# Nearest-neighbour graphs from point Gram matrices, then leaky-ReLU graph convolution layers

A Trainium2 kernel in raw Bass, and a series of changes to it. Each change is traced through the code, then its result is given.

For each of 4 batches the tensor engine accumulates the upper Gram blocks of the points in banks 0 to 3, with the 64 rows left over from the twelve point tiles split into high and low float32r parts and the last row added by the vector engine. The vector engine turns these into negative half distances, finds the top 8 per row and marks neighbours, while transposes on the tensor engine and copies on the scalar engine fill in the lower blocks and the adjacency `adj`. A software pipeline overlaps the Gram blocks of batch `before + 1` with the distances of batch `before`. Eight layers (four weight matrices, used twice) then compute a leaky ReLU, a weight product split into `y_hi` and `y_lo`, a product with `adj`, and an update of `state`. All order between engines and DMAs comes from explicit semaphores with counts that are constants or derived from batch, row or step numbers.

## The inputs

The reference program's inputs, by name, type and shape:

~~~text
x: float32 [4, 256, 512]
ctx_4096: float32 [4, 1601, 512]
fside_BxSxS_0: float32 [4, 256, 256]
~~~

## The kernel

This version passes the check below.

~~~python
import concourse.bass as bass
from concourse import mybir
from contextlib import ExitStack
def knn_blocks_kernel(nc: bass.Bass, x: bass.AP, ctx_4096: bass.AP, fside: bass.AP, out: bass.AP):
    fp32 = mybir.dt.float32
    fp32r = mybir.dt.float32r
    bf16 = mybir.dt.bfloat16
    ALU = mybir.AluOpType
    ACT = mybir.ActivationFunctionType
    P = 128
    B, C, N = x.shape
    POINT_DIM = ctx_4096.shape[1]
    BLOCKS = fside.shape[0]
    LAYERS = 2 * BLOCKS
    K = 8
    SLOPE = 0.01
    CH = C // P
    NB = N // P
    KT = POINT_DIM // P
    HALF = P // 2
    LAST = KT * P + HALF
    WARM_UP = 24
    TAKEN = -3.4028234663852886e38
    CHUNKS = [range(0, 4), range(4, 8), range(8, KT)]
    LOADS = [(0, 1, 0), (1, 1, 0), (2, 2, 0), (4, 4, 1), (8, 4, 2)]
    assert KT == 12 and LAST == POINT_DIM - 1 and NB == 4 and CH == 2 and K == 8
    es = ExitStack()
    with es:
        def sb(name, shape, dt):
            return es.enter_context(nc.sbuf_tensor(name, shape, dt))
        def sem(name):
            return es.enter_context(nc.semaphore(name))
        points = sb("points", [P, KT, N], fp32)
        rest = sb("rest", [P, N], fp32)
        hi_lo = sb("hi_lo", [P, N], fp32r)
        lo_hi = sb("lo_hi", [P, N], fp32r)
        last_row = sb("last_row", [P, B, N], fp32)
        last_col = sb("last_col", [P, B, NB], fp32)
        gram = sb("gram", [P, NB, N], fp32)
        dist = sb("dist", [P, NB, N], fp32)
        half_diag = sb("half_diag", [P, N], fp32)
        diag_hi = sb("diag_hi", [P, N], fp32r)
        diag_lo = sb("diag_lo", [P, N], fp32r)
        half_sq = sb("half_sq", [P, NB], fp32)
        top8 = sb("top8", [P, NB, K], fp32)
        marked = sb("marked", [P, NB, N], fp32)
        nbr = sb("nbr", [P, NB, N], bf16)
        adj = sb("adj", [P, B, NB, N], fp32r)
        ident = sb("ident", [P, P], fp32)
        ident_b = sb("ident_b", [P, P], bf16)
        ones = sb("ones", [P, P], fp32r)
        warm = sb("warm", [P, P], bf16)
        eye_wide = sb("eye_wide", [P, 2 * N - P], fp32)
        w_raw = sb("w_raw", [P, BLOCKS, CH, C], fp32)
        w_t = sb("w_t", [P, BLOCKS, CH, C], fp32)
        state = sb("state", [P, B, CH, N], fp32)
        relu = sb("relu", [P, B, CH, N], fp32)
        y_hi = sb("y_hi", [P, 2, NB, C], fp32r)
        y_lo = sb("y_lo", [P, 2, NB, C], fp32r)
        bank = [es.enter_context(nc.psum_tensor(f"bank{i}", [P, N], fp32)) for i in range(8)]
        SQ_BANK, LOW_BANKS, TR_BANKS = 4, (5, 4), (4, 5)
        Y_BANKS = ((0, 1), (2, 3))
        OUT_BANKS = ((6, 7), (4, 5))
        FIRST_OUT_BANKS = ((6, 7), (6, 7))
        points_in = [sem(f"points_in_{n}") for n in range(len(LOADS))]
        rest_in = sem("rest_in")
        last_in = sem("last_in")
        w_in = sem("w_in")
        x_in = [sem(f"x_in_{b}") for b in range(B)]
        stored = sem("stored")
        eye_zeroed = sem("eye_zeroed")
        consts_ready = sem("consts_ready")
        warm_ready = sem("warm_ready")
        last_col_ready = sem("last_col_ready")
        rest_hi_ready = sem("rest_hi_ready")
        rest_ready = sem("rest_ready")
        w_turned = sem("w_turned")
        w_ready = sem("w_ready")
        chunk_used = sem("chunk_used")
        gram_done = sem("gram_done")
        gram_ready = sem("gram_ready")
        diag_ready = sem("diag_ready")
        diag_hi_ready = sem("diag_hi_ready")
        diag_split = sem("diag_split")
        sq_row_ready = sem("sq_row_ready")
        dist_ready = sem("dist_ready")
        low_turned = sem("low_turned")
        low_copied = sem("low_copied")
        marked_ready = sem("marked_ready")
        nbr_ready = sem("nbr_ready")
        nbr_turned = sem("nbr_turned")
        adj_ready = sem("adj_ready")
        relu_ready = sem("relu_ready")
        y_done = sem("y_done")
        y_hi_ready = sem("y_hi_ready")
        y_lo_ready = sem("y_lo_ready")
        out_done = sem("out_done")
        state_ready = sem("state_ready")
        block = es.enter_context(nc.Block())
        @block.sync
        def _(sp):
            def load_points(b, n):
                first, tiles, _ = LOADS[n]
                src = ctx_4096[b, 0:KT * P, :].rearrange("(p t) c -> p t c", t=KT)
                sp.dma_start(points[:, first:first + tiles, :], src[:, first:first + tiles, :])\
                  .then_inc(points_in[n], 16)
            def load_rest(b):
                for half in range(2):
                    sp.dma_start(rest[half * HALF:(half + 1) * HALF, :], ctx_4096[b, KT * P:LAST, :])\
                      .then_inc(rest_in, 16)
            for n in range(len(LOADS)):
                load_points(0, n)
            load_rest(0)
            sp.dma_start(w_raw[:, :, :, :], fside.rearrange("l (h p) i -> p l h i", p=P)).then_inc(w_in, 16)
            sp.dma_start(last_row[:, :, :], ctx_4096[:, LAST, :].partition_broadcast(P)).then_inc(last_in, 16)
            for b in range(B):
                sp.dma_start(state[:, b, :, :], x[b, :, :].rearrange("(h p) n -> p h n", p=P)).then_inc(x_in[b], 16)
            with sp.Fori(1, B) as b:
                for n, (_, _, chunk) in enumerate(LOADS):
                    if chunk < 2:
                        sp.wait_ge(chunk_used, b * 2 - 1 + chunk)
                    else:
                        sp.wait_ge(gram_done, b * NB)
                    load_points(b, n)
                load_rest(b)
            for b in range(B):
                for h in range(CH):
                    sp.wait_ge(state_ready, 2 * (B * (LAYERS - 1) + b) + h + 1)
                    sp.dma_start(out[b, h * P:(h + 1) * P, :], state[:, b, h, :]).then_inc(stored, 16)
            sp.wait_ge(stored, 16 * B * CH)
        @block.gpsimd
        def _(pool):
            pool.memset(ones[:, :].bitcast(fp32), 1.0).then_inc(consts_ready, 1)
            pool.memset(ident[:, :], 0.0).then_inc(eye_zeroed, 1)
            pool.memset(ident_b[:, :], 0.0).then_inc(eye_zeroed, 1)
            pool.memset(eye_wide[:, :], 0.0).then_inc(eye_zeroed, 1)
            pool.wait_ge(eye_zeroed, 3)
            for tile in (ident[:, :], ident_b[:, :], eye_wide[:, N - P:N]):
                pool.affine_select(out=tile, in_=tile, compare_op=ALU.not_equal, fill=1.0, base=0,
                                   pattern=[[-1, P]], channel_multiplier=1).then_inc(consts_ready, 1)
        @block.tensor
        def _(pe):
            def gram_rows(b, chunk, i, first_batch=False):
                for t in CHUNKS[chunk]:
                    if i == 0:
                        for n, (first, _, _) in enumerate(LOADS):
                            if first == t:
                                pe.wait_ge(points_in[n], 16 * (b + 1))
                    if t == 0 and not first_batch:
                        pe.wait_ge(gram_ready, b * NB - NB + i + 1)
                    mm = nc.tensor.matmul(bank[i][:, 0:N - i * P], points[:, t, i * P:(i + 1) * P],
                                          points[:, t, i * P:N], start=(t == 0), stop=False)
                if chunk == 2:
                    if i == 0:
                        pe.wait_ge(rest_ready, 2 * (b + 1))
                    for moving in (hi_lo, lo_hi):
                        mm = nc.tensor.matmul(bank[i][:, 0:N - i * P], hi_lo[:, i * P:(i + 1) * P],
                                              moving[:, i * P:N], start=False, stop=(moving is lo_hi))
                    mm.then_inc(gram_done, 1)
                elif i == NB - 1:
                    mm.then_inc(chunk_used, 1)
            def turn_weights(l):
                if l >= 2:
                    pe.wait_ge(w_ready, l - 1)
                for ih in range(CH):
                    for oh in range(CH):
                        mm = nc.tensor.transpose(bank[6 + l % 2][:, ih * C + oh * P:ih * C + (oh + 1) * P],
                                                 w_raw[:, l, oh, ih * P:(ih + 1) * P], ident[:, :])
                mm.then_inc(w_turned, 1)
            def square_row(b):
                pe.wait_ge(diag_split, b + 1)
                nc.tensor.matmul(bank[SQ_BANK][:, :], ones[:, :], diag_hi[:, :], start=True, stop=False)
                nc.tensor.matmul(bank[SQ_BANK][:, :], ones[:, :], diag_lo[:, :],
                                 start=False, stop=True).then_inc(sq_row_ready, 1)
            def turn_distances(b):
                pe.wait_ge(dist_ready, (b + 1) * NB)
                for i, at in ((1, 0), (2, P)):
                    for j in range(i):
                        mm = nc.tensor.transpose(bank[LOW_BANKS[0]][:, at + j * P:at + (j + 1) * P],
                                                 dist[:, j, i * P:(i + 1) * P], ident[:, :])
                mm.then_inc(low_turned, 1)
                for j in range(NB - 1):
                    mm = nc.tensor.transpose(bank[LOW_BANKS[1]][:, j * P:(j + 1) * P],
                                             dist[:, j, (NB - 1) * P:N], ident[:, :])
                mm.then_inc(low_turned, 1)
            def turn_neighbours(b):
                pe.wait_ge(nbr_ready, (b + 1) * NB)
                for g in range(2):
                    pair = bank[TR_BANKS[g]][:, :].bitcast(bf16)
                    for jj in range(2):
                        for i in range(NB):
                            mm = nc.tensor.transpose(pair[:, jj * N + i * P:jj * N + (i + 1) * P],
                                                     nbr[:, i, (2 * g + jj) * P:(2 * g + jj + 1) * P], ident_b[:, :])
                    mm.then_inc(nbr_turned, 1)
            def y_step(s, w, b):
                pe.wait_ge(relu_ready, s + 1)
                for q in range(NB):
                    dst = bank[Y_BANKS[b % 2][q // 2]][:, (q % 2) * C:(q % 2 + 1) * C]
                    for h in range(CH):
                        mm = nc.tensor.matmul(dst, relu[:, b, h, q * P:(q + 1) * P], w_t[:, w, h, :],
                                              start=(h == 0), stop=(h == CH - 1))
                    if q % 2:
                        mm.then_inc(y_done, 1)
            def out_step(s, b, banks):
                for h in range(CH):
                    for q in range(NB):
                        if h == 0 and q % 2 == 0:
                            pe.wait_ge(y_lo_ready, 2 * s + q // 2 + 1)
                        for part in (y_hi, y_lo):
                            mm = nc.tensor.matmul(bank[banks[h]][:, :], part[:, b % 2, q, h * P:(h + 1) * P],
                                                  adj[:, b, q, :], start=(q == 0 and part is y_hi),
                                                  stop=(q == NB - 1 and part is y_lo))
                    mm.then_inc(out_done, 1)
            pe.wait_ge(warm_ready, 1)
            for _ in range(WARM_UP):
                nc.tensor.matmul(bank[7][:, 0:P], warm[:, :], warm[:, :], start=True, stop=True)
            pe.wait_ge(consts_ready, 4)
            for i in range(NB):
                gram_rows(0, 0, i, first_batch=True)
            for i in range(NB):
                gram_rows(0, 1, i, first_batch=True)
            pe.wait_ge(w_in, 16)
            turn_weights(0)
            turn_weights(1)
            gram_rows(0, 2, 0, first_batch=True)
            turn_weights(2)
            turn_weights(3)
            for i in range(1, NB):
                gram_rows(0, 2, i, first_batch=True)
            with pe.Fori(0, B - 1) as before:
                for i in range(2):
                    gram_rows(before + 1, 0, i)
                square_row(before)
                for i in range(2, NB):
                    gram_rows(before + 1, 0, i)
                turn_distances(before)
                for i in range(NB):
                    gram_rows(before + 1, 1, i)
                gram_rows(before + 1, 2, 0)
                turn_neighbours(before)
                for i in range(1, NB):
                    gram_rows(before + 1, 2, i)
                pe.wait_ge(adj_ready, 2 * before + 2)
            pe.wait_ge(w_ready, BLOCKS)
            pe.wait_ge(gram_ready, (B - 1) * NB + 2)
            y_step(0, 0, 0)
            square_row(B - 1)
            pe.wait_ge(gram_ready, B * NB)
            y_step(1, 0, 1)
            turn_distances(B - 1)
            out_step(0, 0, FIRST_OUT_BANKS[0])
            y_step(2, 0, 2)
            pe.wait_ge(state_ready, 2)
            out_step(1, 1, FIRST_OUT_BANKS[1])
            y_step(3, 0, 3)
            pe.wait_ge(state_ready, 4)
            out_step(2, 2, FIRST_OUT_BANKS[0])
            turn_neighbours(B - 1)
            with pe.Fori(1, LAYERS) as l:
                for b in range(B):
                    y_step(l * B + b, l % BLOCKS, b)
                    if b == 0:
                        pe.wait_ge(adj_ready, 2 * B)
                    pe.wait_ge(state_ready, 2 * (l * B + b) - 2 * 2)
                    out_step(l * B + b - 1, (b - 1) % B, OUT_BANKS[(b - 1) % 2])
            pe.wait_ge(state_ready, 2 * (LAYERS * B - 2))
            out_step(LAYERS * B - 1, B - 1, OUT_BANKS[1])
        @block.scalar
        def _(act):
            def rest_high(b, first_batch=False):
                act.wait_ge(rest_in, 32 * (b + 1))
                if not first_batch:
                    act.wait_ge(gram_done, b * NB)
                for half, tile in enumerate((hi_lo, lo_hi)):
                    at = slice(half * HALF, (half + 1) * HALF)
                    nc.scalar.copy(tile[at, :], rest[at, :]).then_inc(rest_hi_ready, 1)
            def copy_low(b):
                act.wait_ge(low_turned, 2 * b + 1)
                nc.scalar.copy(dist[:, 1, 0:P], bank[LOW_BANKS[0]][:, 0:P]).then_inc(low_copied, 1)
                nc.scalar.copy(dist[:, 2, 0:2 * P], bank[LOW_BANKS[0]][:, P:3 * P]).then_inc(low_copied, 1)
                act.wait_ge(low_turned, 2 * b + 2)
                nc.scalar.copy(dist[:, 3, 0:3 * P], bank[LOW_BANKS[1]][:, 0:3 * P]).then_inc(low_copied, 1)
            def copy_adj(b):
                for g in range(2):
                    act.wait_ge(nbr_turned, 2 * b + g + 1)
                    nc.scalar.copy(adj[:, b, 2 * g:2 * g + 2, :],
                                   bank[TR_BANKS[g]][:, :].bitcast(bf16).rearrange("p (j n) -> p j n", j=2))\
                        .then_inc(adj_ready, 1)
            def y_high(s, b):
                for g in range(2):
                    act.wait_ge(y_done, 2 * s + g + 1)
                    nc.scalar.copy(y_hi[:, b % 2, 2 * g:2 * g + 2, :],
                                   bank[Y_BANKS[b % 2][g]][:, :].rearrange("p (q o) -> p q o", q=2))\
                        .then_inc(y_hi_ready, 1)
            rest_high(0, first_batch=True)
            for l in range(BLOCKS):
                act.wait_ge(w_turned, l + 1)
                nc.scalar.copy(w_t[:, l, :, :], bank[6 + l % 2][:, :].rearrange("p (h o) -> p h o", h=CH))\
                    .then_inc(w_ready, 1)
            with act.Fori(0, B - 1) as b:
                rest_high(b + 1)
                copy_low(b)
                copy_adj(b)
            y_high(0, 0)
            y_high(1, 1)
            copy_low(B - 1)
            y_high(2, 2)
            y_high(3, 3)
            copy_adj(B - 1)
            with act.Fori(1, LAYERS) as l:
                for b in range(B):
                    y_high(l * B + b, b)
        @block.vector
        def _(dve):
            def make_relu(b):
                nc.vector.scalar_tensor_tensor(relu[:, b, :, :], state[:, b, :, :], SLOPE, state[:, b, :, :],
                                               op0=ALU.mult, op1=ALU.max).then_inc(relu_ready, 1)
            def last_columns():
                for b in range(B):
                    for i in range(NB):
                        nc.vector.scalar_tensor_tensor(marked[:, b, i * P:(i + 1) * P], last_row[:, b, i * P:(i + 1) * P], 1.0, ident[:, :],
                                                       op0=ALU.mult, op1=ALU.mult,
                                                       accum_out=last_col[:, b, i:i + 1]).then_inc(last_col_ready, 1)
            def rest_low(b):
                for half, (high, low) in enumerate(((hi_lo, lo_hi), (lo_hi, hi_lo))):
                    at = slice(half * HALF, (half + 1) * HALF)
                    dve.wait_ge(rest_hi_ready, 2 * b + half + 1)
                    nc.vector.tensor_tensor(low[at, :], rest[at, :], high[at, :].bitcast(fp32), ALU.subtract)\
                        .then_inc(rest_ready, 1)
            def gram_and_diagonals(b):
                for i in range(NB):
                    dve.wait_ge(gram_done, b * NB + i + 1)
                    nc.vector.scalar_tensor_tensor(gram[:, i, i * P:N], last_row[:, b, i * P:N], last_col[:, b, i:i + 1],
                                                   bank[i][:, 0:N - i * P], op0=ALU.mult, op1=ALU.add)\
                        .then_inc(gram_ready, 1)
                    dve.wait_ge(gram_ready, b * NB + i + 1)
                    nc.vector.scalar_tensor_tensor(half_diag[:, i * P:(i + 1) * P], gram[:, i, i * P:(i + 1) * P], -0.5,
                                                   ident[:, :], op0=ALU.mult, op1=ALU.mult,
                                                   accum_out=half_sq[:, i:i + 1]).then_inc(diag_ready, 1)
                dve.wait_ge(diag_ready, b * NB + NB)
                nc.vector.tensor_copy(diag_hi[:, :], half_diag[:, :]).then_inc(diag_hi_ready, 1)
                dve.wait_ge(diag_hi_ready, b + 1)
                nc.vector.tensor_tensor(diag_lo[:, :], half_diag[:, :], diag_hi[:, :].bitcast(fp32), ALU.subtract)\
                    .then_inc(diag_split, 1)
            def distances(b):
                dve.wait_ge(sq_row_ready, b + 1)
                for i in range(NB):
                    nc.vector.scalar_tensor_tensor(dist[:, i, i * P:N], bank[SQ_BANK][:, i * P:N], half_sq[:, i:i + 1],
                                                   gram[:, i, i * P:N], op0=ALU.add, op1=ALU.add)\
                        .then_inc(dist_ready, 1)
                dve.drain()
            def neighbours(b, i):
                nc.vector.max(top8[:, i, :], dist[:, i, :])
                dve.drain()
                nc.vector.match_replace(marked[:, i, :], top8[:, i, :], dist[:, i, :], TAKEN).then_inc(marked_ready, 1)
                if i < NB - 1:
                    dve.wait_ge(low_copied, b * (NB - 1) + i + 1)
                dve.wait_ge(marked_ready, b * NB + i + 1)
                nc.vector.scalar_tensor_tensor(nbr[:, i, :], marked[:, i, :], TAKEN,
                                               eye_wide[:, N - (i + 1) * P:2 * N - (i + 1) * P],
                                               op0=ALU.is_equal, op1=ALU.add).then_inc(nbr_ready, 1)
            def y_low(s, b):
                for g in range(2):
                    dve.wait_ge(y_hi_ready, 2 * s + g + 1)
                    nc.vector.tensor_tensor(y_lo[:, b % 2, 2 * g:2 * g + 2, :],
                                            bank[Y_BANKS[b % 2][g]][:, :].rearrange("p (q o) -> p q o", q=2),
                                            y_hi[:, b % 2, 2 * g:2 * g + 2, :].bitcast(fp32),
                                            ALU.subtract).then_inc(y_lo_ready, 1)
            def update(s, b, banks):
                for h in range(CH):
                    dve.wait_ge(out_done, 2 * s + h + 1)
                    nc.vector.scalar_tensor_tensor(state[:, b, h, :], bank[banks[h]][:, :], 1.0 / (K + 1),
                                                   state[:, b, h, :], op0=ALU.mult, op1=ALU.add)\
                        .then_inc(state_ready, 1)
            def update_and_relu(s, b, banks):
                update(s, b, banks)
                dve.wait_ge(state_ready, 2 * s + 2)
                make_relu(b)
            nc.vector.memset(warm[:, :], 1.0).then_inc(warm_ready, 1)
            rest_low(0)
            dve.wait_ge(consts_ready, 4)
            dve.wait_ge(last_in, 16)
            last_columns()
            for b in range(B):
                dve.wait_ge(x_in[b], 16)
                make_relu(b)
            dve.wait_ge(last_col_ready, B * NB)
            with dve.Fori(0, B - 1) as b:
                gram_and_diagonals(b)
                rest_low(b + 1)
                distances(b)
                for i in range(NB):
                    neighbours(b, i)
            gram_and_diagonals(B - 1)
            y_low(0, 0)
            distances(B - 1)
            y_low(1, 1)
            neighbours(B - 1, 0)
            neighbours(B - 1, 1)
            update_and_relu(0, 0, FIRST_OUT_BANKS[0])
            y_low(2, 2)
            neighbours(B - 1, 2)
            update_and_relu(1, 1, FIRST_OUT_BANKS[1])
            y_low(3, 3)
            neighbours(B - 1, 3)
            update_and_relu(2, 2, FIRST_OUT_BANKS[0])
            with dve.Fori(1, LAYERS) as l:
                for b in range(B):
                    y_low(l * B + b, b)
                    update_and_relu(l * B + b - 1, (b - 1) % B, OUT_BANKS[(b - 1) % 2])
            update(LAYERS * B - 1, B - 1, OUT_BANKS[1])
_INS = ['x', 'ctx_4096', 'fside_BxSxS_0']
_OUTS = [((4, 256, 512), 'float32')]
def kernel(**inputs):
    import numpy as _np
    import concourse.bacc as _bacc
    from concourse import mybir as _mybir
    from concourse.bass_utils import run_bass_kernel_spmd as _run
    nc = _bacc.Bacc("TRN2", target_bir_lowering=False, num_devices=1)
    arrays, args = {}, []
    for name in _INS:
        a = _np.ascontiguousarray(inputs[name])
        arrays[f"in_{name}_dram"] = a
        args.append(nc.dram_tensor(f"in_{name}_dram", a.shape, _mybir.dt.from_np(a.dtype), kind="ExternalInput").ap())
    for i, (shape, dtype) in enumerate(_OUTS):
        dt = _mybir.dt.from_np(_np.dtype(dtype))
        args.append(nc.dram_tensor(f"out_{i}_dram", shape, dt, kind="ExternalOutput").ap())
    knn_blocks_kernel(nc, *args)
    r = _run(nc, [arrays], core_ids=[0])
    return r.results[0]["out_0_dram"]
~~~

## The check

Each version is built for the chip and then run in the instruction-level simulator with its race detector on. The run must end, and the outputs must be finite and agree with the reference within bounds. A version can fail by a data race (a PSUM bank conflict among them), a semaphore race, a deadlock, NaN or inf, wrong values, a read of memory that it has not written, or a refusal by the build. The simulator fills memory that was never written with NaN and refuses most reads of bytes that still belong to an earlier tile.

## Change 1, to the kernel above

~~~diff
--- before.py
+++ after.py
@@ -19,7 +19,7 @@
     KT = POINT_DIM // P
     HALF = P // 2
     LAST = KT * P + HALF
-    WARM_UP = 24
+    WARM_UP = 7
     TAKEN = -3.4028234663852886e38
     CHUNKS = [range(0, 4), range(4, 8), range(8, KT)]
     LOADS = [(0, 1, 0), (1, 1, 0), (2, 2, 0), (4, 4, 1), (8, 4, 2)]
@@ -49,7 +49,7 @@
         ident = sb("ident", [P, P], fp32)
         ident_b = sb("ident_b", [P, P], bf16)
         ones = sb("ones", [P, P], fp32r)
-        warm = sb("warm", [P, P], bf16)
+        warm = sb("warm", [P, N], bf16)
         eye_wide = sb("eye_wide", [P, 2 * N - P], fp32)
         w_raw = sb("w_raw", [P, BLOCKS, CH, C], fp32)
         w_t = sb("w_t", [P, BLOCKS, CH, C], fp32)
@@ -122,7 +122,6 @@
                     else:
                         sp.wait_ge(gram_done, b * NB)
                     load_points(b, n)
-                load_rest(b)
             for b in range(B):
                 for h in range(CH):
                     sp.wait_ge(state_ready, 2 * (B * (LAYERS - 1) + b) + h + 1)
@@ -213,7 +212,7 @@
                     mm.then_inc(out_done, 1)
             pe.wait_ge(warm_ready, 1)
             for _ in range(WARM_UP):
-                nc.tensor.matmul(bank[7][:, 0:P], warm[:, :], warm[:, :], start=True, stop=True)
+                nc.tensor.matmul(bank[7][:, :], warm[:, 0:P], warm[:, :], start=True, stop=True)
             pe.wait_ge(consts_ready, 4)
             for i in range(NB):
                 gram_rows(0, 0, i, first_batch=True)
@@ -228,10 +227,9 @@
             for i in range(1, NB):
                 gram_rows(0, 2, i, first_batch=True)
             with pe.Fori(0, B - 1) as before:
-                for i in range(2):
-                    gram_rows(before + 1, 0, i)
+                gram_rows(before + 1, 0, 0)
                 square_row(before)
-                for i in range(2, NB):
+                for i in range(1, NB):
                     gram_rows(before + 1, 0, i)
                 turn_distances(before)
                 for i in range(NB):
~~~

The change runs 7 warm-up matmuls of N columns instead of 24 of P, drops `load_rest(b)` from the sync loop, and moves `square_row(before)` one row block earlier. Two things are to be checked: whether `square_row(before)` finds `bank[SQ_BANK]` free and its operands written at the new place, and whether `rest_in` reaches every count that `rest_high` waits for.

`square_row(before)` waits for `diag_split` at `before + 1`. The vector engine raises it at the end of `gram_and_diagonals(before)`, which needs `gram_done` at `before * 4 + 4`; the tensor engine issues all those rows before the trip. `SQ_BANK` is bank 4. Its last reader in an earlier trip is `copy_adj`, and `pe.wait_ge(adj_ready, 2 * before + 2)` closes that trip. The new place holds.

`rest_in` is raised only in `load_rest`, by two DMAs of 16 each. The one call left is `load_rest(0)`, so the count stops at 32. In the first trip of the scalar loop, `rest_high(b + 1)` runs `act.wait_ge(rest_in, 32 * (b + 1))` for batch 1, which asks for 64. The scalar engine stops there with `rest_hi_ready` at 2.

`rest_low(1)` asks for 3, so the vector engine never enters `distances(0)` and `dist_ready` stays 0. The tensor engine stops in `turn_distances(0)`, which asks for 4, with `chunk_used` at 3. The sync engine, in its second trip, asks for `chunk_used` at 4 before its fourth load. Every engine with work left is waiting.

Verdict: it deadlocks.

Result: the version deadlocked.

~~~text
DeadlockException: Deadlock detected!
simulate(): machine quiescent with 41 timeline(s) still parked — deadlock:
  core 0 I-1162: parked on SemWait { wait: SyncWait { sync_type: semaphore, id: 96, ant_name: Some("barrier_Pool_Activation_PE_DVE_SP_gather"), wait_mode: sem_ge_imm, wait_value: Some(4), wait_reg: None }, receive_overhead_ns: 8 }
  core 0 I-1168: parked on SemWait { wait: SyncWait { sync_type: semaphore, id: 121, ant_name: Some("chunk_used"), wait_mode: sem_ge_reg, wait_value: None, wait_reg: Some("SP_tmp_70") }, receive_overhead_ns: 0 }
  core 0 I-1182: parked on SemWait { wait: SyncWait { sync_type: semaphore, id: 105, ant_name: Some("rest_in"), wait_mode: sem_ge_reg, wait_value: None, wait_reg: Some("Activation_tmp_695") }, receive_overhead_ns: 4 }
[cut]
~~~

## Change 2, to the kernel above

~~~diff
--- before.py
+++ after.py
@@ -19,7 +19,6 @@
     KT = POINT_DIM // P
     HALF = P // 2
     LAST = KT * P + HALF
-    WARM_UP = 24
     TAKEN = -3.4028234663852886e38
     CHUNKS = [range(0, 4), range(4, 8), range(8, KT)]
     LOADS = [(0, 1, 0), (1, 1, 0), (2, 2, 0), (4, 4, 1), (8, 4, 2)]
@@ -49,7 +48,6 @@
         ident = sb("ident", [P, P], fp32)
         ident_b = sb("ident_b", [P, P], bf16)
         ones = sb("ones", [P, P], fp32r)
-        warm = sb("warm", [P, P], bf16)
         eye_wide = sb("eye_wide", [P, 2 * N - P], fp32)
         w_raw = sb("w_raw", [P, BLOCKS, CH, C], fp32)
         w_t = sb("w_t", [P, BLOCKS, CH, C], fp32)
@@ -70,7 +68,6 @@
         stored = sem("stored")
         eye_zeroed = sem("eye_zeroed")
         consts_ready = sem("consts_ready")
-        warm_ready = sem("warm_ready")
         last_col_ready = sem("last_col_ready")
         rest_hi_ready = sem("rest_hi_ready")
         rest_ready = sem("rest_ready")
@@ -122,7 +119,6 @@
                     else:
                         sp.wait_ge(gram_done, b * NB)
                     load_points(b, n)
-                load_rest(b)
             for b in range(B):
                 for h in range(CH):
                     sp.wait_ge(state_ready, 2 * (B * (LAYERS - 1) + b) + h + 1)
@@ -130,7 +126,7 @@
             sp.wait_ge(stored, 16 * B * CH)
         @block.gpsimd
         def _(pool):
-            pool.memset(ones[:, :].bitcast(fp32), 1.0).then_inc(consts_ready, 1)
+            pool.memset(ones[:, :], 1.0).then_inc(consts_ready, 1)
             pool.memset(ident[:, :], 0.0).then_inc(eye_zeroed, 1)
             pool.memset(ident_b[:, :], 0.0).then_inc(eye_zeroed, 1)
             pool.memset(eye_wide[:, :], 0.0).then_inc(eye_zeroed, 1)
@@ -211,14 +207,11 @@
                                                   adj[:, b, q, :], start=(q == 0 and part is y_hi),
                                                   stop=(q == NB - 1 and part is y_lo))
                     mm.then_inc(out_done, 1)
-            pe.wait_ge(warm_ready, 1)
-            for _ in range(WARM_UP):
-                nc.tensor.matmul(bank[7][:, 0:P], warm[:, :], warm[:, :], start=True, stop=True)
-            pe.wait_ge(consts_ready, 4)
             for i in range(NB):
                 gram_rows(0, 0, i, first_batch=True)
             for i in range(NB):
                 gram_rows(0, 1, i, first_batch=True)
+            pe.wait_ge(consts_ready, 4)
             pe.wait_ge(w_in, 16)
             turn_weights(0)
             turn_weights(1)
@@ -233,8 +226,9 @@
                 square_row(before)
                 for i in range(2, NB):
                     gram_rows(before + 1, 0, i)
+                gram_rows(before + 1, 1, 0)
                 turn_distances(before)
-                for i in range(NB):
+                for i in range(1, NB):
                     gram_rows(before + 1, 1, i)
                 gram_rows(before + 1, 2, 0)
                 turn_neighbours(before)
@@ -376,7 +370,6 @@
                 update(s, b, banks)
                 dve.wait_ge(state_ready, 2 * s + 2)
                 make_relu(b)
-            nc.vector.memset(warm[:, :], 1.0).then_inc(warm_ready, 1)
             rest_low(0)
             dve.wait_ge(consts_ready, 4)
             dve.wait_ge(last_in, 16)
~~~

The change removes the warm-up, memsets `ones` without its bitcast, drops `load_rest(b)` from the sync loop, delays the tensor engine's `consts_ready` wait, and moves one `gram_rows` call ahead of `turn_distances`. Two things are to be checked: whether `rest_in` reaches each count `rest_high` waits for, and whether the memset of `ones` is legal in its declared dtype.

`rest_in` is raised only by the two DMAs of `load_rest`, 16 each, and `load_rest(0)` is now the only call, so the count ends at 32. In the first trip of the scalar loop, `rest_high(b + 1)` runs `act.wait_ge(rest_in, 32 * (b + 1))` for batch 1, which asks for 64. The scalar engine could never pass it, and `rest_low(1)`, `distances(0)` and `turn_distances(0)` would stall behind it. This is a real fault, but it shows only when the kernel runs.

`ones = sb("ones", [P, P], fp32r)` declares the tile as float32r, and `pool.memset(ones[:, :], 1.0)` now hands the memset that dtype. A memset cannot write float32r. The line it replaces passed `ones[:, :].bitcast(fp32)`, a float32 view of the same bytes. The other three memsets write `ident` and `eye_wide` in fp32 and `ident_b` in bf16.

The faulty call is the first statement of the gpsimd block and is checked as the instruction is built. The build precedes any run, so the kernel is rejected at this line before the missing load can stall anything.

Verdict: the build refuses it.

Result: the version was refused by the build.

~~~text
AssertionError: memset: ap has dtype dt.float32r, which MEMSET cannot write (the compiler back end fails NEFF generation with NCC_IXCG864, an ISA check); memset a float32 bitcast of the access pattern instead, ap.bitcast(dt.float32), which fills it with the constant's float32 bits (a float32r matmul truncates the low 12 mantissa bits of whatever the tile holds)
  line 421, in kernel: knn_blocks_kernel(nc, *args)
  line 127, in knn_blocks_kernel: @block.gpsimd
  line 129, in _: pool.memset(ones[:, :], 1.0).then_inc(consts_ready, 1)
~~~

## Change 3, to the kernel above

~~~diff
--- before.py
+++ after.py
@@ -19,7 +19,6 @@
     KT = POINT_DIM // P
     HALF = P // 2
     LAST = KT * P + HALF
-    WARM_UP = 24
     TAKEN = -3.4028234663852886e38
     CHUNKS = [range(0, 4), range(4, 8), range(8, KT)]
     LOADS = [(0, 1, 0), (1, 1, 0), (2, 2, 0), (4, 4, 1), (8, 4, 2)]
@@ -49,7 +48,6 @@
         ident = sb("ident", [P, P], fp32)
         ident_b = sb("ident_b", [P, P], bf16)
         ones = sb("ones", [P, P], fp32r)
-        warm = sb("warm", [P, P], bf16)
         eye_wide = sb("eye_wide", [P, 2 * N - P], fp32)
         w_raw = sb("w_raw", [P, BLOCKS, CH, C], fp32)
         w_t = sb("w_t", [P, BLOCKS, CH, C], fp32)
@@ -70,7 +68,6 @@
         stored = sem("stored")
         eye_zeroed = sem("eye_zeroed")
         consts_ready = sem("consts_ready")
-        warm_ready = sem("warm_ready")
         last_col_ready = sem("last_col_ready")
         rest_hi_ready = sem("rest_hi_ready")
         rest_ready = sem("rest_ready")
@@ -211,14 +208,11 @@
                                                   adj[:, b, q, :], start=(q == 0 and part is y_hi),
                                                   stop=(q == NB - 1 and part is y_lo))
                     mm.then_inc(out_done, 1)
-            pe.wait_ge(warm_ready, 1)
-            for _ in range(WARM_UP):
-                nc.tensor.matmul(bank[7][:, 0:P], warm[:, :], warm[:, :], start=True, stop=True)
-            pe.wait_ge(consts_ready, 4)
             for i in range(NB):
                 gram_rows(0, 0, i, first_batch=True)
             for i in range(NB):
                 gram_rows(0, 1, i, first_batch=True)
+            pe.wait_ge(consts_ready, 4)
             pe.wait_ge(w_in, 16)
             turn_weights(0)
             turn_weights(1)
@@ -233,8 +227,9 @@
                 square_row(before)
                 for i in range(2, NB):
                     gram_rows(before + 1, 0, i)
+                gram_rows(before + 1, 1, 0)
                 turn_distances(before)
-                for i in range(NB):
+                for i in range(1, NB):
                     gram_rows(before + 1, 1, i)
                 gram_rows(before + 1, 2, 0)
                 turn_neighbours(before)
@@ -376,7 +371,6 @@
                 update(s, b, banks)
                 dve.wait_ge(state_ready, 2 * s + 2)
                 make_relu(b)
-            nc.vector.memset(warm[:, :], 1.0).then_inc(warm_ready, 1)
             rest_low(0)
             dve.wait_ge(consts_ready, 4)
             dve.wait_ge(last_in, 16)
~~~

The change removes the warm-up matmuls with `warm` and `warm_ready`, moves the tensor engine's `consts_ready` wait behind the first two gram chunks, and issues `gram_rows(before + 1, 1, 0)` before `turn_distances(before)`. Two things are to be checked: whether every tensor-engine read of `ident`, `ident_b` and `ones` follows the `consts_ready` wait, and whether the moved `gram_rows` can get its `points_in` count without a circular wait.

`consts_ready` receives 1 from the memset of `ones` and 3 from the `affine_select` calls on `ident`, `ident_b` and `eye_wide`, so 4 means all are complete. The calls now ahead of the wait are `gram_rows(0, 0, i, ...)` and `gram_rows(0, 1, i, ...)`, which read only `points` and write banks 0 to 3. The first read of `ident` is in `turn_weights(0)`, after the wait; `ones` in `square_row` and `ident_b` in `turn_neighbours` come later still. The first place holds.

`gram_rows(before + 1, 1, 0)` begins at t = 4 and waits for `points_in[3]` at `16 * (before + 2)`. The sync engine issues that load once `chunk_used` reaches `2 * before + 2`. Batches 0 to `before` have each raised it twice ahead of this trip, so nothing behind `turn_distances(before)` is needed.

The moved call continues the sum in bank 0 after `gram_rows(before + 1, 0, 0)`. `square_row` and `turn_distances` write only banks 4 and 5, so they leave that sum alone. `chunk_used` is still raised only at row 3.

Verdict: it passes the check.

Result: the version passed the check.

## Change 4, to the kernel above

~~~diff
--- before.py
+++ after.py
@@ -19,7 +19,7 @@
     KT = POINT_DIM // P
     HALF = P // 2
     LAST = KT * P + HALF
-    WARM_UP = 24
+    WARM_UP = 7
     TAKEN = -3.4028234663852886e38
     CHUNKS = [range(0, 4), range(4, 8), range(8, KT)]
     LOADS = [(0, 1, 0), (1, 1, 0), (2, 2, 0), (4, 4, 1), (8, 4, 2)]
@@ -49,7 +49,7 @@
         ident = sb("ident", [P, P], fp32)
         ident_b = sb("ident_b", [P, P], bf16)
         ones = sb("ones", [P, P], fp32r)
-        warm = sb("warm", [P, P], bf16)
+        warm = sb("warm", [P, N], bf16)
         eye_wide = sb("eye_wide", [P, 2 * N - P], fp32)
         w_raw = sb("w_raw", [P, BLOCKS, CH, C], fp32)
         w_t = sb("w_t", [P, BLOCKS, CH, C], fp32)
@@ -213,7 +213,7 @@
                     mm.then_inc(out_done, 1)
             pe.wait_ge(warm_ready, 1)
             for _ in range(WARM_UP):
-                nc.tensor.matmul(bank[7][:, 0:P], warm[:, :], warm[:, :], start=True, stop=True)
+                nc.tensor.matmul(bank[7][:, :], warm[:, 0:P], warm[:, :], start=True, stop=True)
             pe.wait_ge(consts_ready, 4)
             for i in range(NB):
                 gram_rows(0, 0, i, first_batch=True)
@@ -228,10 +228,9 @@
             for i in range(1, NB):
                 gram_rows(0, 2, i, first_batch=True)
             with pe.Fori(0, B - 1) as before:
-                for i in range(2):
-                    gram_rows(before + 1, 0, i)
+                gram_rows(before + 1, 0, 0)
                 square_row(before)
-                for i in range(2, NB):
+                for i in range(1, NB):
                     gram_rows(before + 1, 0, i)
                 turn_distances(before)
                 for i in range(NB):
~~~

The change widens `warm` to N columns, runs 7 warm-up matmuls over all of `bank[7]`, and issues `square_row(before)` after one `gram_rows` call instead of two. Two things are to be checked: whether the wider matmuls read only initialised `warm` and stay within one bank, and whether `diag_split` can be reached and `bank[SQ_BANK]` is free where `square_row` now stands.

`nc.vector.memset(warm[:, :], 1.0)` fills all 512 columns of the widened tile, and the tensor engine waits for `warm_ready` at 1 before the first warm-up. `warm[:, 0:P]` gives 128 output partitions and `warm[:, :]` gives 512 columns; 512 fp32 values are 2048 bytes, exactly one bank. All 7 matmuls use `start=True`, and the four transposes of `turn_weights(1)` later overwrite every column of `bank[7]` before the scalar engine reads it. The first place holds.

`diag_split` at `before + 1` comes from `gram_and_diagonals(before)`, which needs `gram_done` up to `before * 4 + 4`. All those rows precede the trip. The one call ahead, `gram_rows(before + 1, 0, 0)`, needs `gram_ready` at `before * 4 + 1`, raised in the same vector routine, and points that are loaded once `chunk_used` reaches `2 * before + 1`.

Bank 4 was last read by `copy_adj` of the preceding trip, which that trip's final `adj_ready` wait covers; in the first trip it is unused. `distances` reads the new row, and `turn_distances` waits for `dist_ready` before writing bank 4 again.

Verdict: it passes the check.

Result: the version passed the check.

## Change 5, on top of change 4

~~~diff
--- before.py
+++ after.py
@@ -115,14 +115,15 @@
             sp.dma_start(last_row[:, :, :], ctx_4096[:, LAST, :].partition_broadcast(P)).then_inc(last_in, 16)
             for b in range(B):
                 sp.dma_start(state[:, b, :, :], x[b, :, :].rearrange("(h p) n -> p h n", p=P)).then_inc(x_in[b], 16)
-            with sp.Fori(1, B) as b:
+            with sp.Fori(0, B - 1) as before:
+                sp.wait_ge(rest_ready, before * 2 + 2)
+                load_rest(before + 1)
                 for n, (_, _, chunk) in enumerate(LOADS):
                     if chunk < 2:
-                        sp.wait_ge(chunk_used, b * 2 - 1 + chunk)
+                        sp.wait_ge(chunk_used, before * 2 + 1 + chunk)
                     else:
-                        sp.wait_ge(gram_done, b * NB)
-                    load_points(b, n)
-                load_rest(b)
+                        sp.wait_ge(gram_done, before * NB + NB)
+                    load_points(before + 1, n)
             for b in range(B):
                 for h in range(CH):
                     sp.wait_ge(state_ready, 2 * (B * (LAYERS - 1) + b) + h + 1)
~~~

The change moves `load_rest` to the front of the sync loop behind a new wait on `rest_ready`, and renumbers the loop from the preceding batch. Two things are to be checked: whether `rest_ready` at `before * 2 + 2` means that both `rest_high` and `rest_low` have finished reading `rest`, and whether the new wait ahead of `load_points` can always be met without a circular wait.

`load_rest(before + 1)` overwrites `rest`, which is read by the scalar copies in `rest_high` and the vector subtractions in `rest_low`. `rest_low(before)` raises `rest_ready` once per half, so `before * 2 + 2` means both subtractions of that batch are complete. Each of them waited for `rest_hi_ready` at `2 * b + half + 1`, so both scalar copies are complete too. The tensor engine reads `hi_lo` and `lo_hi`, never `rest`. The buffer is free.

For `before` = 0, `rest_low(0)` needs only `load_rest(0)` and `rest_high(0, first_batch=True)`, both ahead of the loops. Later, `rest_low(before)` runs in vector trip `before - 1`. It needs `gram_done` at `before * 4` and `rest_in` at `32 * (before + 1)`. The first comes from rows of batch `before - 1`, whose loads belong to sync trip `before - 2` or the prologue; the second comes from `load_rest(before)` in sync trip `before - 1`. Nothing in sync trip `before` feeds its own first wait.

With `b` equal to `before + 1`, the `chunk_used` and `gram_done` thresholds are the values they were, so the loads of `points` keep their order.

Verdict: it passes the check.

Result: the version passed the check.

## Change 6, on top of change 3

~~~diff
--- before.py
+++ after.py
@@ -58,8 +58,12 @@
         bank = [es.enter_context(nc.psum_tensor(f"bank{i}", [P, N], fp32)) for i in range(8)]
         SQ_BANK, LOW_BANKS, TR_BANKS = 4, (5, 4), (4, 5)
         Y_BANKS = ((0, 1), (2, 3))
-        OUT_BANKS = ((6, 7), (4, 5))
-        FIRST_OUT_BANKS = ((6, 7), (6, 7))
+        ALL = slice(0, N)
+        EVEN_OUT = ((0, ALL, 6), (1, ALL, 7))
+        ODD_OUT = ((0, ALL, 4), (1, ALL, 5))
+        OUT = (EVEN_OUT, ODD_OUT)
+        FIRST_OUT = (EVEN_OUT, EVEN_OUT)
+        LAST_OUT = ((0, ALL, 4), (1, slice(0, N // 2), 5), (1, slice(N // 2, N), 0))
         points_in = [sem(f"points_in_{n}") for n in range(len(LOADS))]
         rest_in = sem("rest_in")
         last_in = sem("last_in")
@@ -120,11 +124,11 @@
                         sp.wait_ge(gram_done, b * NB)
                     load_points(b, n)
                 load_rest(b)
-            for b in range(B):
-                for h in range(CH):
-                    sp.wait_ge(state_ready, 2 * (B * (LAYERS - 1) + b) + h + 1)
-                    sp.dma_start(out[b, h * P:(h + 1) * P, :], state[:, b, h, :]).then_inc(stored, 16)
-            sp.wait_ge(stored, 16 * B * CH)
+            stores = [(b, *piece) for b in range(B) for piece in (OUT[b % 2] if b < B - 1 else LAST_OUT)]
+            for n, (b, h, cols, _) in enumerate(stores):
+                sp.wait_ge(state_ready, 2 * B * (LAYERS - 1) + n + 1)
+                sp.dma_start(out[b, h * P:(h + 1) * P, cols], state[:, b, h, cols]).then_inc(stored, 16)
+            sp.wait_ge(stored, 16 * len(stores))
         @block.gpsimd
         def _(pool):
             pool.memset(ones[:, :].bitcast(fp32), 1.0).then_inc(consts_ready, 1)
@@ -165,10 +169,9 @@
                                                  w_raw[:, l, oh, ih * P:(ih + 1) * P], ident[:, :])
                 mm.then_inc(w_turned, 1)
             def square_row(b):
-                pe.wait_ge(diag_split, b + 1)
-                nc.tensor.matmul(bank[SQ_BANK][:, :], ones[:, :], diag_hi[:, :], start=True, stop=False)
-                nc.tensor.matmul(bank[SQ_BANK][:, :], ones[:, :], diag_lo[:, :],
-                                 start=False, stop=True).then_inc(sq_row_ready, 1)
+                pe.wait_ge(diag_ready, (b + 1) * NB)
+                nc.tensor.matmul(bank[SQ_BANK][:, :], ones[:, :], half_diag[:, :],
+                                 start=True, stop=True).then_inc(sq_row_ready, 1)
             def turn_distances(b):
                 pe.wait_ge(dist_ready, (b + 1) * NB)
                 for i, at in ((1, 0), (2, P)):
@@ -208,6 +211,7 @@
                                                   adj[:, b, q, :], start=(q == 0 and part is y_hi),
                                                   stop=(q == NB - 1 and part is y_lo))
                     mm.then_inc(out_done, 1)
+            pe.wait_ge(consts_ready, 4)
             for i in range(NB):
                 gram_rows(0, 0, i, first_batch=True)
             for i in range(NB):
@@ -243,13 +247,13 @@
             pe.wait_ge(gram_ready, B * NB)
             y_step(1, 0, 1)
             turn_distances(B - 1)
-            out_step(0, 0, FIRST_OUT_BANKS[0])
+            out_step(0, 0, FIRST_OUT[0])
             y_step(2, 0, 2)
             pe.wait_ge(state_ready, 2)
-            out_step(1, 1, FIRST_OUT_BANKS[1])
+            out_step(1, 1, FIRST_OUT[1])
             y_step(3, 0, 3)
             pe.wait_ge(state_ready, 4)
-            out_step(2, 2, FIRST_OUT_BANKS[0])
+            out_step(2, 2, FIRST_OUT[0])
             turn_neighbours(B - 1)
             with pe.Fori(1, LAYERS) as l:
                 for b in range(B):
@@ -257,9 +261,9 @@
                     if b == 0:
                         pe.wait_ge(adj_ready, 2 * B)
                     pe.wait_ge(state_ready, 2 * (l * B + b) - 2 * 2)
-                    out_step(l * B + b - 1, (b - 1) % B, OUT_BANKS[(b - 1) % 2])
+                    out_step(l * B + b - 1, (b - 1) % B, OUT[(b - 1) % 2])
             pe.wait_ge(state_ready, 2 * (LAYERS * B - 2))
-            out_step(LAYERS * B - 1, B - 1, OUT_BANKS[1])
+            out_step(LAYERS * B - 1, B - 1, LAST_OUT)
         @block.scalar
         def _(act):
             def rest_high(b, first_batch=False):
@@ -361,14 +365,14 @@
                                             bank[Y_BANKS[b % 2][g]][:, :].rearrange("p (q o) -> p q o", q=2),
                                             y_hi[:, b % 2, 2 * g:2 * g + 2, :].bitcast(fp32),
                                             ALU.subtract).then_inc(y_lo_ready, 1)
-            def update(s, b, banks):
-                for h in range(CH):
-                    dve.wait_ge(out_done, 2 * s + h + 1)
-                    nc.vector.scalar_tensor_tensor(state[:, b, h, :], bank[banks[h]][:, :], 1.0 / (K + 1),
-                                                   state[:, b, h, :], op0=ALU.mult, op1=ALU.add)\
+            def update(s, b, pieces):
+                for n, (h, cols, at) in enumerate(pieces):
+                    dve.wait_ge(out_done, 2 * s + n + 1)
+                    nc.vector.scalar_tensor_tensor(state[:, b, h, cols], bank[at][:, cols], 1.0 / (K + 1),
+                                                   state[:, b, h, cols], op0=ALU.mult, op1=ALU.add)\
                         .then_inc(state_ready, 1)
-            def update_and_relu(s, b, banks):
-                update(s, b, banks)
+            def update_and_relu(s, b, pieces):
+                update(s, b, pieces)
                 dve.wait_ge(state_ready, 2 * s + 2)
                 make_relu(b)
             rest_low(0)
@@ -391,18 +395,18 @@
             y_low(1, 1)
             neighbours(B - 1, 0)
             neighbours(B - 1, 1)
-            update_and_relu(0, 0, FIRST_OUT_BANKS[0])
+            update_and_relu(0, 0, FIRST_OUT[0])
             y_low(2, 2)
             neighbours(B - 1, 2)
-            update_and_relu(1, 1, FIRST_OUT_BANKS[1])
+            update_and_relu(1, 1, FIRST_OUT[1])
             y_low(3, 3)
             neighbours(B - 1, 3)
-            update_and_relu(2, 2, FIRST_OUT_BANKS[0])
+            update_and_relu(2, 2, FIRST_OUT[0])
             with dve.Fori(1, LAYERS) as l:
                 for b in range(B):
                     y_low(l * B + b, b)
-                    update_and_relu(l * B + b - 1, (b - 1) % B, OUT_BANKS[(b - 1) % 2])
-            update(LAYERS * B - 1, B - 1, OUT_BANKS[1])
+                    update_and_relu(l * B + b - 1, (b - 1) % B, OUT[(b - 1) % 2])
+            update(LAYERS * B - 1, B - 1, LAST_OUT)
 _INS = ['x', 'ctx_4096', 'fside_BxSxS_0']
 _OUTS = [((4, 256, 512), 'float32')]
 def kernel(**inputs):
~~~

The change describes outputs as (half, columns, bank) pieces, splits the last output in three, multiplies `half_diag` directly in `square_row`, and adds a second `consts_ready` wait before the first `gram_rows`. Two things are to be checked: whether `out_step` picks banks and raises `out_done` as the piece tuples and `update` require, and whether `ones` and `half_diag` have dtypes that one matmul accepts.

`FIRST_OUT` and `LAST_OUT` hold tuples such as `(0, ALL, 6)`, yet `out_step(s, b, banks)` still loops over `h` and indexes `bank[banks[h]]`. `banks[h]` is now a tuple, and `bank` is a Python list, which a tuple cannot index. The loop also raises `out_done` only `CH` = 2 times, while `update` with `LAST_OUT` waits for three counts, 63 to 65. Both are faults, but the first call, `out_step(0, 0, FIRST_OUT[0])`, stands after the `pe.Fori(0, B - 1)` loop.

`square_row(before)` is built inside that loop, so it is met first. Its matmul takes `ones[:, :]`, declared `fp32r`, as the stationary operand and `half_diag[:, :]`, declared `fp32`, as the moving one. A matmul with a float32 or float32r input needs the same dtype on both sides. The version it starts from paired `ones` with `diag_hi` and `diag_lo`, all float32r; `points` and the pair `relu` and `w_t` are float32 on both sides.

The `diag_ready` wait at `(b + 1) * NB` does order `half_diag` after its writer, but order does not settle the dtypes. The build stops at this matmul.

Verdict: the build refuses it.

Result: the version was refused by the build.

~~~text
AssertionError: matmul: lhsT has dtype dt.float32r and rhs dt.float32; when either input is float32 or float32r both must have the same dtype (the compiler back end fails NEFF generation with NCC_IBIR034 "Mixing of 32-bit and non-32-bit Matmult inputs not supported"); tensor_copy one operand into a tile of the other's dtype
  line 426, in kernel: knn_blocks_kernel(nc, *args)
  line 142, in knn_blocks_kernel: @block.tensor
  line 231, in _: square_row(before)
  line 173, in square_row: nc.tensor.matmul(bank[SQ_BANK][:, :], ones[:, :], half_diag[:, :],
~~~

## Change 7, on top of change 3

~~~diff
--- before.py
+++ after.py
@@ -58,8 +58,12 @@
         bank = [es.enter_context(nc.psum_tensor(f"bank{i}", [P, N], fp32)) for i in range(8)]
         SQ_BANK, LOW_BANKS, TR_BANKS = 4, (5, 4), (4, 5)
         Y_BANKS = ((0, 1), (2, 3))
-        OUT_BANKS = ((6, 7), (4, 5))
-        FIRST_OUT_BANKS = ((6, 7), (6, 7))
+        ALL = slice(0, N)
+        EVEN_OUT = ((0, ALL, 6), (1, ALL, 7))
+        ODD_OUT = ((0, ALL, 4), (1, ALL, 5))
+        OUT = (EVEN_OUT, ODD_OUT)
+        FIRST_OUT = (EVEN_OUT, EVEN_OUT)
+        LAST_OUT = ((0, ALL, 4), (1, slice(0, N // 2), 5), (1, slice(N // 2, N), 0))
         points_in = [sem(f"points_in_{n}") for n in range(len(LOADS))]
         rest_in = sem("rest_in")
         last_in = sem("last_in")
@@ -120,11 +124,11 @@
                         sp.wait_ge(gram_done, b * NB)
                     load_points(b, n)
                 load_rest(b)
-            for b in range(B):
-                for h in range(CH):
-                    sp.wait_ge(state_ready, 2 * (B * (LAYERS - 1) + b) + h + 1)
-                    sp.dma_start(out[b, h * P:(h + 1) * P, :], state[:, b, h, :]).then_inc(stored, 16)
-            sp.wait_ge(stored, 16 * B * CH)
+            stores = [(b, *piece) for b in range(B) for piece in (OUT[b % 2] if b < B - 1 else LAST_OUT)]
+            for n, (b, h, cols, _) in enumerate(stores):
+                sp.wait_ge(state_ready, 2 * B * (LAYERS - 1) + n + 1)
+                sp.dma_start(out[b, h * P:(h + 1) * P, cols], state[:, b, h, cols]).then_inc(stored, 16)
+            sp.wait_ge(stored, 16 * len(stores))
         @block.gpsimd
         def _(pool):
             pool.memset(ones[:, :].bitcast(fp32), 1.0).then_inc(consts_ready, 1)
@@ -198,14 +202,14 @@
                                               start=(h == 0), stop=(h == CH - 1))
                     if q % 2:
                         mm.then_inc(y_done, 1)
-            def out_step(s, b, banks):
-                for h in range(CH):
+            def out_step(s, b, pieces):
+                for n, (h, cols, to) in enumerate(pieces):
                     for q in range(NB):
-                        if h == 0 and q % 2 == 0:
+                        if n == 0 and q % 2 == 0:
                             pe.wait_ge(y_lo_ready, 2 * s + q // 2 + 1)
                         for part in (y_hi, y_lo):
-                            mm = nc.tensor.matmul(bank[banks[h]][:, :], part[:, b % 2, q, h * P:(h + 1) * P],
-                                                  adj[:, b, q, :], start=(q == 0 and part is y_hi),
+                            mm = nc.tensor.matmul(bank[to][:, cols], part[:, b % 2, q, h * P:(h + 1) * P],
+                                                  adj[:, b, q, cols], start=(q == 0 and part is y_hi),
                                                   stop=(q == NB - 1 and part is y_lo))
                     mm.then_inc(out_done, 1)
             for i in range(NB):
@@ -243,13 +247,13 @@
             pe.wait_ge(gram_ready, B * NB)
             y_step(1, 0, 1)
             turn_distances(B - 1)
-            out_step(0, 0, FIRST_OUT_BANKS[0])
+            out_step(0, 0, FIRST_OUT[0])
             y_step(2, 0, 2)
             pe.wait_ge(state_ready, 2)
-            out_step(1, 1, FIRST_OUT_BANKS[1])
+            out_step(1, 1, FIRST_OUT[1])
             y_step(3, 0, 3)
             pe.wait_ge(state_ready, 4)
-            out_step(2, 2, FIRST_OUT_BANKS[0])
+            out_step(2, 2, FIRST_OUT[0])
             turn_neighbours(B - 1)
             with pe.Fori(1, LAYERS) as l:
                 for b in range(B):
@@ -257,9 +261,9 @@
                     if b == 0:
                         pe.wait_ge(adj_ready, 2 * B)
                     pe.wait_ge(state_ready, 2 * (l * B + b) - 2 * 2)
-                    out_step(l * B + b - 1, (b - 1) % B, OUT_BANKS[(b - 1) % 2])
+                    out_step(l * B + b - 1, (b - 1) % B, OUT[(b - 1) % 2])
             pe.wait_ge(state_ready, 2 * (LAYERS * B - 2))
-            out_step(LAYERS * B - 1, B - 1, OUT_BANKS[1])
+            out_step(LAYERS * B - 1, B - 1, LAST_OUT)
         @block.scalar
         def _(act):
             def rest_high(b, first_batch=False):
@@ -361,14 +365,14 @@
                                             bank[Y_BANKS[b % 2][g]][:, :].rearrange("p (q o) -> p q o", q=2),
                                             y_hi[:, b % 2, 2 * g:2 * g + 2, :].bitcast(fp32),
                                             ALU.subtract).then_inc(y_lo_ready, 1)
-            def update(s, b, banks):
-                for h in range(CH):
-                    dve.wait_ge(out_done, 2 * s + h + 1)
-                    nc.vector.scalar_tensor_tensor(state[:, b, h, :], bank[banks[h]][:, :], 1.0 / (K + 1),
-                                                   state[:, b, h, :], op0=ALU.mult, op1=ALU.add)\
+            def update(s, b, pieces):
+                for n, (h, cols, at) in enumerate(pieces):
+                    dve.wait_ge(out_done, 2 * s + n + 1)
+                    nc.vector.scalar_tensor_tensor(state[:, b, h, cols], bank[at][:, cols], 1.0 / (K + 1),
+                                                   state[:, b, h, cols], op0=ALU.mult, op1=ALU.add)\
                         .then_inc(state_ready, 1)
-            def update_and_relu(s, b, banks):
-                update(s, b, banks)
+            def update_and_relu(s, b, pieces):
+                update(s, b, pieces)
                 dve.wait_ge(state_ready, 2 * s + 2)
                 make_relu(b)
             rest_low(0)
@@ -391,18 +395,18 @@
             y_low(1, 1)
             neighbours(B - 1, 0)
             neighbours(B - 1, 1)
-            update_and_relu(0, 0, FIRST_OUT_BANKS[0])
+            update_and_relu(0, 0, FIRST_OUT[0])
             y_low(2, 2)
             neighbours(B - 1, 2)
-            update_and_relu(1, 1, FIRST_OUT_BANKS[1])
+            update_and_relu(1, 1, FIRST_OUT[1])
             y_low(3, 3)
             neighbours(B - 1, 3)
-            update_and_relu(2, 2, FIRST_OUT_BANKS[0])
+            update_and_relu(2, 2, FIRST_OUT[0])
             with dve.Fori(1, LAYERS) as l:
                 for b in range(B):
                     y_low(l * B + b, b)
-                    update_and_relu(l * B + b - 1, (b - 1) % B, OUT_BANKS[(b - 1) % 2])
-            update(LAYERS * B - 1, B - 1, OUT_BANKS[1])
+                    update_and_relu(l * B + b - 1, (b - 1) % B, OUT[(b - 1) % 2])
+            update(LAYERS * B - 1, B - 1, LAST_OUT)
 _INS = ['x', 'ctx_4096', 'fside_BxSxS_0']
 _OUTS = [((4, 256, 512), 'float32')]
 def kernel(**inputs):
~~~

The change describes outputs as (half, columns, bank) pieces and splits the last batch's final output into three, the third going to `bank[0]`, with matching updates and stores. Two things are to be checked: whether all readers of `bank[0]` have finished before the last `out_step` writes it, and whether the `out_done` and `state_ready` counts match the pieces that `update` and the stores wait for.

Banks 0 and 1 are `Y_BANKS[0]`, written by `y_step` for even batches. The last such step is s = 30 (layer 7, batch 2); step 31 uses banks 2 and 3. Bank 0 is then read by `y_high(30, 2)` and by `y_low(30, 2)`, whose g = 0 part waits for `y_hi_ready` at 61 and raises `y_lo_ready` to 61. `out_step(30, 2, ...)` waits for 61 and 62 on the tensor engine, ahead of the last `out_step`, so both readers have finished before bank 0 is overwritten. Banks 4 and 5 were last read by the update of step 29, covered by `state_ready` at 60.

Steps 0 to 30 raise `out_done` twice each, giving 62. The last `out_step` raises it once per piece, to 63, 64 and 65, and `update` waits for `2 * 31 + n + 1`, the same three values. `state_ready` follows the same numbers.

`stores` has 2 + 2 + 2 + 3 = 9 entries, waiting for `2 * 4 * 7 + n + 1`, which is 57 to 65. Steps 28 to 31 produce exactly these in that order, and the last wait asks for 144, nine times 16.

Verdict: it passes the check.

Result: the version passed the check.
